# A change to a kernel

A Trainium2 kernel in Tile. Each change is traced through the code before it is run; then its result is given, and at the end why.

## The kernel

This version passes the check below. Parts that the changes do not touch are left out, as marked.

~~~python
from contextlib import ExitStack, nullcontext
import concourse.bass as bass
import concourse.tile as tile
from concourse import bass_isa, mybir
from concourse._compat import with_exitstack
from concourse.masks import make_identity
F32 = mybir.dt.float32
F32R = mybir.dt.float32r
BF16 = mybir.dt.bfloat16
U8 = mybir.dt.uint8
AF = mybir.ActivationFunctionType
ALU = mybir.AluOpType
AX = mybir.AxisListType
PSUM = bass.MemoryType.PSUM
P = 128
BN_EPS = 1e-6
LN_EPS = 1e-5
NEG_BIG = -9000000000000000.0
TINY = 1e-30
(G_ENC, B_ENC, MB_ENC, MG_ENC, MBETA_ENC, MB_DEC, MG_DEC, MBETA_DEC, Q_B, K_B) = range(10)
NPRM = 10
@with_exitstack
# ... lines 23 to 47 left out
):
    nc = tc.nc
    N, F = x.shape
    H = w0.shape[1]
    C = F // P
    NT = (N + P - 1) // P
    NFULL = N // P
    BLOCKS = [(i * P, min(P, N - i * P)) for i in range(NT)]
    BANK = 512
    Q = 32
    REST = N - NFULL * P
    assert 0 < REST <= Q and C * Q == P
    const = ctx.enter_context(tc.tile_pool(name="const", bufs=1))
    big = ctx.enter_context(tc.tile_pool(name="big", bufs=1))
    small = ctx.enter_context(tc.tile_pool(name="small", bufs=4))
    ident = const.tile([P, P], F32, name="ident")
    make_identity(nc, ident)
    prm_sb = const.tile([P, NPRM, C], F32, name="prm_sb")
    rdeg = const.tile([P, NT], F32, name="rdeg")
    ones = const.tile([P, P], F32, name="ones")
    nc.vector.memset(ones, 1.0)
    quarters = const.tile([P, C, Q], F32, name="quarters")
# ... lines 70 to 78 left out
    def rows_tile(name):
        return big.tile([P, NT, F], F32, tag="rows", name=name)
    def load_weight(pool, w, name):
        t = pool.tile([P, C, F], F32, tag=name, name=name)
        nc.sync.dma_start(t, w.rearrange("(c p) o -> p c o", p=P))
        return t
    def load_row(pool, v, name):
        t = pool.tile([P, F], F32, tag=name, name=name)
        nc.sync.dma_start(t, v.partition_broadcast(P))
        return t
    def inv_std(dst, var, eps):
        nc.vector.tensor_scalar(dst, var, eps, None, ALU.add)
        nc.scalar.activation(dst, dst, AF.Sqrt)
        nc.vector.reciprocal(dst, dst)
    def row_stats(y, n):
        st = small.tile([P, 6], F32, tag="ln_st", name="ln_st")
        nc.vector.bn_stats(st[:n], y)
        mv = small.tile([P, 2], F32, tag="ln_mv", name="ln_mv")
        nc.vector.bn_aggr(mv[:n], st[:n])
        rstd = small.tile([P, 1], F32, tag="ln_rstd", name="ln_rstd")
        inv_std(rstd[:n], mv[:n, 1:2], LN_EPS)
        return mv[:n, 0:1], rstd[:n]
    def layer_norm(dst, y, n):
        mean, rstd = row_stats(y, n)
        nc.vector.tensor_scalar(dst, y, mean, rstd, ALU.subtract, ALU.mult)
    def project_rows(ps, xt, w, n):
        for c in range(C):
            nc.tensor.matmul(ps[:n], xt[:, c, :n], w[:, c, :], start=(c == 0), stop=(c == C - 1))
    NHALF, HB, HP = 2, 3, 2
    HW = 2 * ((N + 3) // 4)
    assert HW <= HB * BANK and NT * P - N < P and NT % 2 == 0
    HSPAN = [(k * HW, min(HW, N - k * HW)) for k in range(NHALF)]
    BW = 2 * ((HW + 2 * HB - 1) // (2 * HB))
    HCH = [[(q * BW, min(BW, w - q * BW)) for q in range(HB)] for _, w in HSPAN]
    CHUNKS = [(h0 + q0, w) for (h0, _), ch in zip(HSPAN, HCH) for q0, w in ch]
    NCH = len(CHUNKS)
    PIECES = [(0, P), (P, CHUNKS[0][1] - P)] + CHUNKS[1:]
    SQ = 4
    SW = 2 * ((HW + 2 * SQ - 1) // (2 * SQ))
    SCH = [[(q * SW, min(SW, w - q * SW)) for q in range(SQ)] for _, w in HSPAN]
    BIG, GUARD = 1.0e30, 1.0 + 2.0**-21
    ORDER = list(range(NT // 2)) + [NT - 1] + list(range(NT // 2, NT - 1))
    ALONE, LAST = 3, 2
    assert ORDER.index(NT - 1) % 2 == ALONE % 2 == NT % 2 + 1
    KEPT = [(8, 11, 14, 18), (1, 4, 7, 9, 11, 14, 17, 20)]
    KEPT = [[ORDER[k] for k in places] for places in KEPT]
    zeros = const.tile([P, NT, NHALF], F32, name="zeros")
    nc.vector.memset(zeros, 0.0)
    dram = ctx.enter_context(tc.tile_pool(name="dram", bufs=1, space=bass.MemoryType.DRAM))
    adj_d = dram.tile([N, N], F32, name="adj_d")
    mqk_d = dram.tile([C, P, C, P], F32, name="mqk_d")
    wqT_d = dram.tile([P, C, P], F32, name="wqT_d")
    wkT_d = dram.tile([P, C, F], F32, name="wkT_d")
    qscale = float(1.0 / F**0.5)
    uq = const.tile([P, C], F32, name="uq")
    feats = ExitStack()
    pf = feats.enter_context(tc.tile_pool(name="feat", bufs=1, side="right"))
    with ExitStack() as l0:
        p0 = l0.enter_context(tc.tile_pool(name="l0", bufs=1))
        kept_d = {
            (hf, p, jt): dram.tile([P, HP, HW], F32, name=f"kept_{hf}_{p}_{jt}")
# ... lines 140 to 144 left out
        f1_d = dram.tile([H, N], F32, name="f1_d")
        SR = SQ * SW // 17
        assert SR <= P and SR * 17 == SQ * SW
        sum_d = dram.tile([H, NHALF, SQ, SW], F32, name="sum_d")
        rs_d = dram.tile([H, NHALF, SQ, SW], F32, name="rs_d")
        def feat_tile(name):
            return pf.tile([P, C, N], F32, tag="feat", name=name)
        ones32 = p0.tile([P, 32], F32, name="ones32")
        nc.vector.memset(ones32, 1.0)
        f2h = p0.tile([P, NT, H], F32, name="f2h")
        nc.vector.memset(f2h[:, NT - 1, :], 0.0)
        HR = (HB - 1) * Q + REST
        def copies(rows):
            for r in range(1, HB):
                nc.gpsimd.dma_start(rows[r * Q : r * Q + REST], rows[:REST])
        bm1 = p0.tile([P, C], F32, name="bm1")
        w0T_sb = p0.tile([P, H, P], F32, name="w0T_sb")
        xw = rows_tile("xw")
        xT_sb = feat_tile("xT_sb")
        def load_mlp(w, name):
            t = pf.tile([P, C, F], F32, tag="mlp_w", name=name)
            nc.sync.dma_start(t, w.rearrange("(c p) o -> p c o", p=P))
            return t
        def project(att, psum):
            held = pf.tile([P, C, F], F32, tag="mlp_w", name="held").rearrange("p c f -> p (c f)")
            w0x = held[:, : H * (P + 2)].rearrange("p (h e) -> p h e", h=H)
            v12 = att.tile([P, H, 2], F32, tag="v12", name="v12", bufs=1)
# ... lines 172 to 175 left out
            for ci, (c0, w) in enumerate(CHUNKS):
# ... lines 177 to 182 left out
                if HB <= ci and len(blocks) < 2:
                    j0 = P * len(blocks)
                    a = att.tile([P, HW], F32, tag="a", name="a", bufs=4)
                    nc.sync.dma_start(a[:, : HSPAN[0][1]], adjT[j0 : j0 + P, : HSPAN[0][1]])
                    blocks.append(a)
            nc.sync.dma_start(prm_sb, prm)
            pv = psum.tile([P, H, 2], F32, tag="psm0", name="pv")
# ... lines 190 to 196 left out
            stage, *f1b = [
                att.tile([P, HW], F32, tag="f1b", name=name, bufs=HP + 1)
                for name in ["f1_rows"] + ["f1b"] * HP
            ]
            def f1_rows(ci, dst):
                c0, w = CHUNKS[ci]
                pf = psum.tile([P, BANK], F32, tag=f"psm{ci % 2}", name="pf")
                for h in range(H):
                    nc.tensor.matmul(
                        pf[32 * h : 32 * h + 32, :w],
                        wv1[:, h, :],
                        xT_sb[:, h, c0 : c0 + w],
                        start=True,
                        stop=True,
                    )
                nc.vector.tensor_copy(dst[:, :w], pf[:, :w])
# ... lines 213 to 220 left out
            def values_of(jt):
                j0, n = BLOCKS[jt]
                pxw = psum.tile([P, H // HP, BANK], F32, tag=f"po{jt % HB}", name="pxw")
# ... lines 224 to 244 left out
            AT_ONCE = NT - 5
            for jt in range(AT_ONCE):
                values_of(jt)
            def rest(step):
                with tc.issue_after(step.ins):
                    for jt in range(AT_ONCE, NT):
                        values_of(jt)
                    for ci in range(HB, NCH):
                        c0, w = CHUNKS[ci]
                        f1c = att.tile([P, BW], F32, tag="rs", name="f1c")
                        f1_rows(ci, f1c)
                        nc.gpsimd.dma_start(f1_d[:, c0 : c0 + w], f1c[0 : 32 * H : 32, :w])
                    copies(xw[:, NT - 1, :])
                    copies(f2h[:, NT - 1, :])
                    nc.vector.tensor_scalar(bm1, prm_sb[:, MB_DEC, :], 1.0, None, ALU.subtract)
            return f1b, blocks, spread, rest
        def spread_sums(att, hf, p):
            w = HSPAN[hf][1]
            t = att.tile([P, HP, HW], F32, tag="rb", name="rb", bufs=1)
            src = rs_d[HP * p : HP * (p + 1), hf]
            even = (SQ - 1) * SW
            for k in range(HP):
# ... lines 267 to 270 left out
                nc.sync.dma_start(
                    t[:, k, even:w],
                    src[k, SQ - 1, SW - (w - even) :].partition_broadcast(P),
                )
            return t
        def attention_pass(values, first, att, psum, finish, f1b=None, blocks=(), spread=None, rest=None, taken={}):
            def count(hf, jt, att, a=None):
                h0, w = HSPAN[hf]
                j0, n = BLOCKS[jt]
                if a is None:
                    a = att.tile([P, HW], F32, tag="a", name="a", bufs=3)
                    nc.sync.dma_start(a[:n, :w], adj_d[j0 : j0 + n, h0 : h0 + w])
                z = att.tile([P, HW], U8, tag="z", name="z", bufs=1)
                nc.vector.tensor_scalar(
                    z[:n, :w],
                    a[:n, :w],
                    -0.5 * BIG,
                    None,
                    ALU.is_lt,
                    ALU.add,
                    accum_out=zeros[:n, jt, hf : hf + 1],
                )
            def form(hf, p, jt, att, prepare, f1b, tv):
                h0, w = HSPAN[hf]
                j0, n = BLOCKS[jt]
                src = adjT if prepare else adj_d
                if prepare and hf == 0 and jt < len(blocks):
                    a = blocks[jt]
                else:
                    a = att.tile([P, HW], F32, tag="a", name="a", bufs=4 if first else 3)
                    early = prepare and hf == 0 and jt < len(blocks) + 2
                    with tc.issue_after(spread.ins) if early else nullcontext():
                        loads.append(
                            nc.sync.dma_start(a[:n, :w], src[j0 : j0 + n, h0 : h0 + w])
                        )
                if n < P:
                    for r in range(HB):
                        if r > 0:
                            nc.sync.dma_start(
                                a[r * Q : r * Q + n, :w], src[j0 : j0 + n, h0 : h0 + w]
                            )
                        if r + 1 < HB:
                            nc.sync.dma_start(
                                a[r * Q + n : (r + 1) * Q, :w], src[: Q - n, h0 : h0 + w]
                            )
                    n = HR
                if prepare:
                    z = att.tile([P, HW], F32, tag="z", name="z", bufs=1)
                    nc.vector.tensor_scalar(z[:n, :w], a[:n, :w], 0.0, None, ALU.is_equal)
                    nc.vector.scalar_tensor_tensor(
                        a[:n, :w], z[:n, :w], -BIG, a[:n, :w], ALU.mult, ALU.add
                    )
                    m = BLOCKS[jt][1]
                    nc.gpsimd.dma_start(adj_d[j0 : j0 + m, h0 : h0 + w], a[:m, :w])
                turn = opening.get(jt) if prepare and hf == 0 else None
                for k in range(HP):
                    h = HP * p + k
                    with tc.issue_after(turn.ins) if turn else nullcontext():
                        tanh = nc.scalar.activation(
                            tv[:, k, :],
                            f1b[k][:n, :w],
                            AF.Tanh,
                            bias=f2h[:n, jt, h : h + 1],
                            scale=0.5,
                        )
                ab = a[:n, :w].unsqueeze(1).to_broadcast([n, HP, w])
                step = nc.vector.scalar_tensor_tensor(tv, tv, GUARD, ab, ALU.add, ALU.mult)
                exp = nc.scalar.activation(tv, tv, AF.Exp, scale=0.5)
                if not opening:
                    opening[1] = tanh
                if len(opening) < 4:
                    opening[len(opening) + 1] = exp
                if not first and p == (jt in KEPT[0]):
                    with tc.issue_after(step.ins):
                        count(hf, jt, att, a)
                return step
            def sum_tiles():
                return [
                    psum.tile([P, BANK], F32, tag=f"psm{k}", name="psm", bufs=1) for k in range(HP)
                ]
# ... lines 351 to 354 left out
            for hf, (h0, w) in enumerate(HSPAN):
                for p in range(H // HP):
                    prepare = first and p == 0
                    if f1b is None or not prepare or hf > 0:
# ... lines 359 to 362 left out
                        if first:
                            f1b = [
                                att.tile([P, HW], F32, tag="f1b", name="f1b", bufs=HP + 1)
# ... lines 366 to 370 left out
                        else:
                            both = att.tile([P, HP, HW], F32, tag="f1b", name="f1b", bufs=2)
# ... lines 373 to 377 left out
                    if first and rest is None:
                        sums = sum_tiles()
                    before = None
                    for place, jt in enumerate(ORDER):
                        n = BLOCKS[jt][1]
                        if place > (3 if first else 0) and later:
                            later.pop(0)()
                        t = att.tile([P, HP, HW], F32, tag="t", name="t", bufs=4)
                        tv = t[:n, :, :w]
                        kept = kept_d.get((hf, p, jt))
                        if kept is None or first:
                            rows = n if n == P else HR
                            with ExitStack() as order:
                                for ins in taken.values() if place == 2 else ():
                                    order.enter_context(tc.issue_after(ins.ins))
                                step = form(hf, p, jt, att, prepare, f1b, t[:rows, :, :w])
                            if rest is not None:
                                rest(step)
                                rest = None
                                sums = sum_tiles()
                            if kept is not None:
                                nc.gpsimd.dma_start(kept[:n, :, :w], tv)
                        else:
                            for r in range(0, P if n == P else HB * Q, P if n == P else Q):
                                nc.sync.dma_start(t[r : r + n, :, :w], kept[:n, :, :w])
                            if p == 0 and jt in KEPT[1]:
                                count(hf, jt, att)
                        if po is None:
                            both = [
                                psum.tile([P, HP, BANK], F32, tag=f"po{q}", name="po", bufs=1)
                                for q in range(HB)
                            ]
                            po = [both[q][:, k, :] for k in range(HP) for q in range(HB)]
                        for k in range(HP):
                            h = HP * p + k
                            for q, (q0, qw) in enumerate(HCH[hf]):
                                r = 0 if n == P else q * Q
                                nc.tensor.matmul(
                                    po[HB * k + q][:, :qw],
                                    values[r : r + n, jt, h * P : (h + 1) * P],
                                    t[r : r + n, k, q0 : q0 + qw],
# ... lines 419 to 421 left out
                        if not first:
                            continue
                        if prepare or not ALONE <= place < NT - LAST:
                            whole, m = [t[:, k, :] for k in range(HP)], n
                        elif n < P:
                            m = P
                            for k in range(HP):
                                nc.vector.tensor_tensor(
                                    whole[k][:n, :w], whole[k][:n, :w], tv[:, k, :], ALU.add
                                )
                        elif before is None:
                            before = t
                            continue
                        else:
                            whole, m = [], P
                            for k, tag in enumerate(("z", "pair")):
                                both = att.tile([P, HW], F32, tag=tag, name="pair", bufs=1)
# ... lines 439 to 457 left out
        def elu(pool, ps, w, bias=None, less=-1.0, dst=None, last=False):
            r = pool.tile([P, BW], F32, tag="elu_r", name="elu_r", bufs=4)[:, :w]
            m = pool.tile([P, BW], F32, tag="elu_m", name="elu_m", bufs=2)[:, :w]
# ... lines 461 to 464 left out
            if last:
                ready = small.tile([P, 1], F32, tag="ready", name="ready")
# ... lines 467 to 471 left out
        def stats_tile(name, k):
            return p0.tile([P, C, k, 6], F32, tag=name, name=name)
        def batch_scale(stats, gamma, name, more=0):
            mv = pf.tile([P, C, 2], F32, name=f"{name}_mv")
            for c in range(C):
                k = stats.shape[2] - (more if c + 1 < C else 0)
                nc.vector.bn_aggr(mv[:, c, :], stats[:, c, :k].rearrange("p k s -> p (k s)"))
            scale = pf.tile([P, C], F32, name=f"{name}_scale")
            inv_std(scale, mv[:, :, 1], BN_EPS)
            nc.vector.tensor_tensor(scale, scale, prm_sb[:, gamma, :], ALU.mult)
            return scale, mv[:, :, 0]
        ready = [None]
        def batch_shift(scale, mean, beta, name):
            shift = pf.tile([P, C], F32, name=f"{name}_shift")
            nc.vector.tensor_tensor(shift, mean, scale, ALU.mult)
            ready[0] = nc.vector.tensor_tensor(shift, prm_sb[:, beta, :], shift, ALU.subtract)
            return shift
# ... lines 489 to 504 left out
        bias = p0.tile([P, 2, C], F32, name="enc_bias")
        with (
            tc.tile_pool(name="att_a", bufs=2) as att,
            tc.tile_pool(name="ps_a", bufs=1, space=PSUM) as psum,
        ):
# ... lines 510 to 513 left out
            def keep(hf, p, po, sums):
# ... lines 515 to 524 left out
                sm = [att.tile([P, BW], F32, tag="rs", name="sm") for _ in range(HP)]
                if not final:
# ... lines 527 to 533 left out
                    few = att.tile([SR, HP, 17], F32, tag="few", name="few", bufs=1)
# ... lines 535 to 540 left out
                    def scaled(k, r, counted):
                        h = HP * p + k
                        q0, qw = SCH[hf][r]
                        dst = ft[:, h, h0 + q0 : h0 + q0 + qw]
                        if not counted:
                            nc.vector.tensor_tensor(dst, dst, rb[:, k, q0 : q0 + qw], ALU.mult)
                        else:
                            nc.vector.bn_stats(stats[:, h, SQ * hf + r, :], dst)
                    return [
                        lambda k=k, r=r, counted=counted: scaled(k, r, counted)
                        for k in range(HP)
                        for r in range(SQ)
                        for counted in (False, True)
                    ]
                sel = att.tile([P, HW], F32, tag="a", name="sel", bufs=4)
                for r in range(SQ):
                    nc.vector.tensor_copy(
                        sel[:, r * P : (r + 1) * P],
                        ident[:, 32 * r : 32 * r + 1].to_broadcast([P, P]),
                    )
                for k in range(HP):
# ... lines 562 to 565 left out
                    for r, (q0, qw) in enumerate(SCH[hf]):
                        pb = psum.tile(
# ... lines 568 to 587 left out
            for name, w in (("wq", wq), ("wk", wk)):
                for part in range(2):
                    tag = "z" if len(raws) == 3 else "a"
                    t = att.tile([P, HW], F32, tag=tag, name=name, bufs=1 if tag == "z" else 4)
# ... lines 592 to 599 left out
            for k, wt in enumerate((wqT, wkT)):
                for o in range(C):
                    slot = o % 2
                    tp = psum.tile([P, BANK], F32, tag=f"psm{slot}", name="tp_w", bufs=1)
# ... lines 604 to 611 left out
        with (
            tc.tile_pool(name="att_c", bufs=1) as att,
            tc.tile_pool(name="ps_c", bufs=1, space=PSUM) as psum,
        ):
            mqk = emb[:, NT - 3 * C : NT - 2 * C, :]
            def merged(c):
                ps = psum.tile([P, F], F32, tag="misc", name="ps_m", bufs=2)
                for o in range(C):
                    nc.tensor.matmul(
                        ps,
                        wqT[:, o, c * P : (c + 1) * P],
                        wkT[:, o, :],
                        start=(o == 0),
                        stop=(o == C - 1),
                    )
                nc.scalar.activation(mqk[:, c, :], ps, AF.Copy, scale=qscale)
# ... lines 628 to 630 left out
            pm = small_product(
                psum.tile([P, F], F32, tag="misc", name="ps_shift", bufs=2),
# ... lines 633 to 656 left out
            pu = small_product(
                psum.tile([P, F], F32, tag="misc", name="ps_u", bufs=2),
# ... lines 659 to 664 left out
            for ci, (c0, w) in enumerate(CHUNKS):
                pss = []
                for o in range(C):
                    if o % HP == 0:
                        slot = (C * ci + o) // HP % HB
                        pair = psum.tile([P, HP, BANK], F32, tag=f"po{slot}", name="ps_mlp")
# ... lines 671 to 689 left out
                while turned < NT and sum(BLOCKS[turned]) <= c0 + w:
                    j0, n = BLOCKS[turned]
                    tp = psum.tile([P, C, P], F32, tag="misc", name="tp_emb", bufs=2)
# ... lines 693 to 726 left out
            def load_x(x_held, ci):
                c0, w = PIECES[ci]
                nc.sync.dma_start(
                    x_held[ci], xT[:, c0 : c0 + w].rearrange("(c p) j -> p c j", p=P)
                )
            def decode(hf, p, po, rb):
                h0, w = HSPAN[hf]
                if p == 0:
                    linked = att.tile([P, HW], BF16, tag="linked", name="linked")
# ... lines 736 to 743 left out
                def take(k, q):
                    h = HP * p + k
                    q0, qw = HCH[hf][q]
                    nc.vector.scalar_tensor_tensor(
                        t[:, h, q0 : q0 + qw],
                        po[HB * k + q][:, :qw],
                        scale2[:, h : h + 1],
                        rb[:, k, q0 : q0 + qw],
                        ALU.mult,
                        ALU.mult,
                    )
                def shifted(k, q):
                    h = HP * p + k
                    q0, qw = HCH[hf][q]
                    y = t[:, h, q0 : q0 + qw]
                    nc.vector.scalar_tensor_tensor(
                        y, y, shift2[:, h : h + 1], linked[:, q0 : q0 + qw], ALU.add, ALU.mult
                    )
                def turn(k, q):
                    h = HP * p + k
                    q0, qw = HCH[hf][q]
                    y = t[:, h, q0 : q0 + qw]
                    ps = po[HB * k + q]
                    if not final:
                        ps = psum.tile([P, BANK], F32, tag="misc", name="ps_y", bufs=2)
                    nc.tensor.matmul(ps[:, :qw], w0T_sb[:, h, :], y, start=True, stop=True)
                    elu(att, ps[:, :qw], qw, dst=y)
                def mlp(q, o, st, wide, part=None):
# ... lines 772 to 776 left out
                    ps = psum.tile([P, BANK], F32, tag="misc", name="ps_dec", bufs=2)
# ... lines 778 to 786 left out
                    if wide:
                        if o == 0:
                            st["r"] = att.tile([P, HP, HW], F32, tag="t", name="r_dec", bufs=4)
# ... lines 790 to 801 left out
                    def add(dst, y, r, o, nth):
                        nc.vector.tensor_tensor(dst, y, r, ALU.add)
                        nc.vector.bn_stats(stats[:, o, nth, :], dst)
# ... lines 805 to 816 left out
                def after(k, q):
                    shifted(k, q)
                    turn(k, q)
# ... lines 820 to 832 left out
                def begin(q):
                    for k in range(HP):
                        take(k, q)
                    for k in range(HP):
                        shifted(k, q)
                def turns(q):
                    for k in range(HP):
                        turn(k, q)
# ... lines 841 to 863 left out
                rest = [
                    att.tile([P, HP, HW], F32, tag="t", name=name, bufs=4).rearrange(
# ... lines 866 to 872 left out
                w1_sb = pf.tile([P, C, F], F32, tag="mlp_w", name="w1_sb")
# ... lines 874 to 893 left out
        dsum = small.tile([P, NT], F32, tag="dsum", name="dsum")
# ... lines 895 to 900 left out
    with (
        tc.tile_pool(name="l1", bufs=1) as p1,
        tc.tile_pool(name="l1ps", bufs=2, space=PSUM) as psum,
        ExitStack() as main,
    ):
        hid_hi = p1.tile([P, NT, F], F32R, name="hid_hi")
        hid_lo = p1.tile([P, NT, F], F32R, name="hid_lo")
        nc.gpsimd.memset(hid_hi[:, NT - 1, :].bitcast(F32), 0.0)
        work = main.enter_context(tc.tile_pool(name="l1w", bufs=2))
        with tc.tile_pool(name="l1a", bufs=1) as pre:
# ... lines 911 to 914 left out
            for ci, (c0, w) in enumerate(PIECES):
# ... lines 916 to 925 left out
                while turned < NT and sum(BLOCKS[turned]) <= c0 + w:
                    it = turned
                    i0, n = BLOCKS[it]
                    tp = psum.tile([P, C, P], F32, tag="po0", name="tp_out")
                    for c in range(C):
                        nc.tensor.transpose(tp[:n, c, :], ot[:, c, i0 : i0 + n], ident)
                    ps = psum.tile([P, F], F32, tag="po1", name="ps_hid")
# ... lines 933 to 935 left out
                    less = small.tile([P, 1], F32, tag="less", name="less")
                    nc.vector.tensor_scalar(less[:n], mean, rstd, -1.0, ALU.mult, ALU.mult)
                    nc.scalar.activation(xs[:n, it, :], rows, AF.Identity, bias=less[:n], scale=rstd)
                    full = pre.tile([P, F], F32, tag="full", name="full")
# ... lines 940 to 953 left out
        pw2 = l2_weights.enter_context(tc.tile_pool(name="l2wt", bufs=1, side="right"))
        G = 4
        later = []
        for g in range(0, NT, G):
# ... lines 958 to 965 left out
            pos = {
                it: psum.tile([P, F], F32, tag=f"po{it - g}", name="ps_nb", bufs=1 + (it - g < 2))
                for it in group
            }
            for jt, (j0, m) in enumerate(BLOCKS):
# ... lines 971 to 973 left out
                raw = work.tile([P, G * P], F32, tag="raw", name="raw", bufs=5)
                a = work.tile([P, G * P], F32R, tag="at", name="at", bufs=3)
# ... lines 976 to 1003 left out
    featp = ctx.enter_context(tc.tile_pool(name="featp", bufs=1))
    GROUP = 3
    lonely = NT % GROUP == 1
    GROUPS = [list(range(g, min(g + GROUP, NT))) for g in range(0, NT - lonely, GROUP)]
    if lonely:
        GROUPS[-1].append(NT - 1)
    GSPAN = [(g[0] * P, sum(BLOCKS[it][1] for it in g)) for g in GROUPS]
    GW = max(w for _, w in GSPAN)
    GB = max(len(g) for g in GROUPS)
    def key_tile(name):
        t = featp.tile([P, C, NFULL * P + Q], F32, tag="keys", name=name)
        nc.vector.memset(t[:, :, N:], 0.0)
        return t
    def transpose_block(psum, dst, it, copy):
        n = BLOCKS[it][1]
        tp = psum.tile([P, C, P], F32, tag="tp", name="tp")
        for c in range(C):
            nc.tensor.transpose(
                tp[:, c, :n], xs[:n, it, c * P : (c + 1) * P], ident[:n, :n]
            )
        copy(dst, tp[:, :, :n])
    def project_wide(psum, w, xt, width, put):
        for o in range(C):
            ps = psum.tile([P, BANK], F32, tag="tp", name="ps_wide")
            for c in range(C):
                nc.tensor.matmul(
                    ps[:, :width],
                    w(c, o),
                    xt(c),
                    start=(c == 0),
                    stop=(c == C - 1),
                )
            put(o, ps[:, :width])
    AHEAD = 3
    def softmax_layer(
        att, psum, later, keys, values, query, score, weigh, finish, after=None, sums=None
    ):
        mirror = after is None
        HOME = {it: gi for gi, group in enumerate(GROUPS) for it in group}
        def key_order(gi):
            late = list(range(NFULL // 2)) + [NT - 1] + list(range(NFULL // 2, NFULL))
            if not mirror:
                return late if gi else list(range(NFULL - 1)) + [NT - 1, NFULL - 1]
            early = [jt for jt in late if HOME[jt] < gi]
            late = [jt for jt in late if HOME[jt] >= gi]
            place = {jt: (k + 0.5) / len(early) for k, jt in enumerate(early)}
            place |= {jt: (k + 0.5) / len(late) for k, jt in enumerate(late)}
            return sorted(place, key=place.get)
        kept = {
            (g, gi): dram.tile([GSPAN[gi][1], GSPAN[g][1]], F32, name=f"scores_{g}_{gi}")
# ... lines 1054 to 1057 left out
        def last_values():
            t = att.tile([P, F], F32, tag="values4", name="values4", bufs=1)
            for c in range(C):
                nc.gpsimd.dma_start(t[c * Q : c * Q + REST], values[:REST, NT - 1, :])
            values4.append(t)
        def load_a(gi, jt):
            c0, w = GSPAN[gi]
            j0, m = BLOCKS[jt]
            a = att.tile([P, GW], F32, tag="a", name="a_cols", bufs=5)
            if m < P:
                nc.vector.memset(a, 0.0)
            for r in range(0, P, P if m == P else Q):
                nc.sync.dma_start(a[r : r + m, :w], adjT[j0 : j0 + m, c0 : c0 + w])
            return a
        def load_kept(gi, jt):
            g = HOME[jt]
            src = kept[g, gi][:, j_in(jt)]
            s = att.tile([P, GB, P], F32, tag="sm", name="s_kept", bufs=3)
            full = sum(BLOCKS[it][1] == P for it in GROUPS[gi])
            nc.sync.dma_start(
                s[:, :full, :], src[: full * P].rearrange("(b p) j -> p b j", p=P)
            )
            for b in range(full, len(GROUPS[gi])):
                n = BLOCKS[GROUPS[gi][b]][1]
                nc.sync.dma_start(s[:n, b, :], src[b * P : b * P + n])
            return s
        def j_in(jt):
            b = jt - GROUPS[HOME[jt]][0]
            return slice(b * P, b * P + BLOCKS[jt][1])
        def one_score(st, k):
# ... lines 1088 to 1091 left out
            ps = psum.tile([P, BANK], F32, tag="ps_s", name="ps_s")
# ... lines 1093 to 1099 left out
            elif m == P:
# ... lines 1101 to 1117 left out
                if after_own:
                    s = att.tile([P, GROUP * P], F32, tag="sraw", name="s_own", bufs=3)
# ... lines 1120 to 1123 left out
            else:
                parts = psum.tile([P, BANK], F32, tag="tp", name="ps_parts")
# ... lines 1126 to 1133 left out
            e = att.tile([P, GW], F32, tag="e", name="e", bufs=NT + AHEAD + 2)
# ... lines 1135 to 1137 left out
            if mirror and HOME[jt] > gi:
                s = att.tile([P, GROUP * P], F32, tag="sraw", name="s_raw", bufs=3)
# ... lines 1140 to 1143 left out
            if k == 1:
                st["mx"] = att.tile([P, GW], F32, tag="mx", name="mx", bufs=1)
# ... lines 1146 to 1151 left out
        def spread_max(st):
# ... lines 1153 to 1156 left out
            tp = psum.tile([P, C, P], F32, tag="tp", name="tp_mx")
            nm = small.tile([P, GB], F32, tag="nm", name="nm")
            dg = att.tile([P, GB, P], F32, tag="dg", name="dg", bufs=1)
# ... lines 1160 to 1177 left out
            pb = psum.tile([P, BANK], F32, tag="tp", name="pb")
# ... lines 1179 to 1190 left out
            st["nmax"] = att.tile([P, GW], F32, tag="nmax", name="nmax", bufs=2)
            nc.scalar.copy(st["nmax"][:, :w], pb[:, :w])
        def one_exp(st, k):
# ... lines 1194 to 1199 left out
            if k == 0:
                st["acc"] = att.tile([P, GW], F32, tag="acc", name="acc", bufs=2)
# ... lines 1202 to 1207 left out
        def one_sum(st, k):
# ... lines 1209 to 1212 left out
            if k == 0:
                st["po"] = [
                    psum.tile([P, F], F32, tag=f"po{(GROUP * gi + b) % C}", name="po", bufs=1)
                    for b in range(C if after is not None else len(GROUPS[gi]))
                ]
            def product(out, lhsT, rhs):
                nc.tensor.matmul(out, lhsT, rhs, start=(k == 0), stop=(k == NT - 1))
# ... lines 1220 to 1237 left out
            if NT - 1 in GROUPS[gi]:
                waiting = st.setdefault("waiting", [])
                waiting.append((e, jt))
                if len(waiting) == C or k == NT - 1:
                    for c, (e, jt) in enumerate(waiting):
                        m = BLOCKS[jt][1]
                        nth = k + 1 - len(waiting) + c
# ... lines 1245 to 1252 left out
        def end(st):
# ... lines 1254 to 1260 left out
            pr = psum.tile([P, BANK], F32, tag="tp", name="pr")
# ... lines 1262 to 1270 left out
            rs = small.tile([P, GB], F32, tag="rs", name="rs")
            for b, it in enumerate(GROUPS[gi]):
                n = BLOCKS[it][1]
                nc.vector.reciprocal(rs[:n, b : b + 1], pr[:n, b : b + 1])
                if after is None and it == NT - 1:
                    po = att.tile([P, F], F32, tag="values4", name="po4", bufs=1)
                    nc.scalar.copy(po, st["po"][b])
                    ps = psum.tile([P, F], F32, tag="tp", name="ps_po4")
# ... lines 1279 to 1286 left out
                if it == NT - 1:
                    held = []
                    def project_parts(b=b):
                        ps = psum.tile([P, F], F32, tag="tp", name="ps_o4")
# ... lines 1291 to 1298 left out
                        po = att.tile([P, F], F32, tag="values4", name="po4", bufs=1)
                        nc.scalar.copy(po, ps)
                        held.append(po)
                    def project_sum(b=b, it=it, n=n):
                        ps = psum.tile([P, F], F32, tag="tp", name="ps_o")
                        nc.tensor.matmul(
                            ps[:n], quarters[:, Q - REST : Q], held[0], start=True, stop=True
                        )
                        finish(it, ps[:n], rs[:n, b : b + 1])()
# ... lines 1308 to 1310 left out
                def project(b=b, it=it, n=n):
                    ps = psum.tile([P, F], F32, tag="tp", name="ps_o")
                    for c in range(C):
                        nc.tensor.matmul(
                            ps[:n],
                            oT[:, c, b * P : b * P + n],
                            after()[:, c, :],
                            start=(c == 0),
                            stop=(c == C - 1),
                        )
                    finish(it, ps[:n], rs[:n, b : b + 1])()
# ... lines 1322 to 1324 left out
        def score_step(t):
            gi, k = divmod(t, NT)
            if k == 0:
                states[gi] = {"gi": gi, "e": [], "q": query(gi), "order": key_order(gi)}
            one_score(states[gi], k)
            if k == 0 and gi > 0:
                spread_max(states[gi - 1])
            if t == total - 1:
                spread_max(states[gi])
        def sum_step(t):
            gi, k = divmod(t, NT)
            if t == 0:
                last_values()
                one_exp(states[0], 0)
            if t + 1 < total:
                one_exp(states[(t + 1) // NT], (t + 1) % NT)
            one_sum(states[gi], k)
            if k == NT - 1:
                end(states.pop(gi))
# ... lines 1344 to 1346 left out
    store = l2_values.enter_context(tc.tile_pool(name="store", bufs=1))
    sup = store.tile([P, NT, F], F32, name="sup")
    natt = const.tile([P, NT], F32, name="natt")
    nc.vector.memset(natt, -3.0e38)
    with (
        tc.tile_pool(name="l2w", bufs=2) as work,
        tc.tile_pool(name="l2ps", bufs=4, space=PSUM) as psum,
    ):
        for gi, group in enumerate(GROUPS):
# ... lines 1356 to 1358 left out
            xt = work.tile([P, C, GW], F32, tag="xt", name="xt_g")
# ... lines 1360 to 1369 left out
            for b, it in enumerate(group):
                n = BLOCKS[it][1]
                ps = psum.tile([P, F], F32, tag="pr", name="ps_sup")
# ... lines 1373 to 1381 left out
                xn = work.tile([P, F], F32, tag="xn", name="xn")
# ... lines 1383 to 1392 left out
        m1 = small.tile([P, 1], F32, tag="m1", name="m1")
        nc.vector.tensor_reduce(m1, natt, AX.X, ALU.max)
        m2 = small.tile([P, 1], F32, tag="m2", name="m2")
        nc.gpsimd.partition_all_reduce(m2, m1, P, bass_isa.ReduceOp.max)
        nc.vector.tensor_scalar(m2, m2, -1.0, None, ALU.mult)
        s1 = small.tile([P, 1], F32, tag="s1", name="s1")
        nc.scalar.activation(natt, natt, AF.Exp, bias=m2, accum_out=s1)
        s2 = small.tile([P, 1], F32, tag="s2", name="s2")
# ... lines 1401 to 1404 left out
    with (
        tc.tile_pool(name="att", bufs=2) as att,
        tc.tile_pool(name="att_ps", bufs=2, space=PSUM) as psum,
    ):
        neg_big = att.tile([P, 1], F32, name="neg_big", bufs=1)
        nc.vector.memset(neg_big, NEG_BIG)
        later = []
        def masked(e, ps, a):
            nc.scalar.activation(a, a, AF.Identity, bias=neg_big[: a.shape[0]], scale=1.0e30)
            nc.vector.scalar_tensor_tensor(e, a, NEG_BIG, ps, ALU.max, ALU.min)
        def times_adj(e, a):
            nc.vector.tensor_tensor(e, e, a, ALU.mult)
        def finish2(it, po, rs):
            i0, n = BLOCKS[it]
            y = xs[:n, it, :]
            nc.vector.tensor_tensor(rs, rs, natt[:n, it : it + 1], ALU.mult)
            nc.vector.scalar_tensor_tensor(y, po, rs, y, ALU.mult, ALU.add)
            def rest():
                layer_norm(y, y, n)
                transpose_block(psum, hT[:, :, i0 : i0 + n], it, nc.scalar.copy)
            return rest
# ... lines 1426 to 1435 left out
        )
        def room(first, blocks, *shape):
            t = sup[:, first : first + blocks, :].rearrange("p t f -> p (t f)")
            size = 1
            for d in shape:
                size *= d
            t = t[:, :size]
            return t.rearrange("p (c w) -> p c w", c=shape[0]) if len(shape) > 1 else t
        weights = {}
        def weights3():
            mqk = []
            for o in range(C):
                if o + 1 < C:
                    t = att.tile([P, GB, P], F32, tag="sm", name=f"mqk{o}", bufs=3)
                    nc.sync.dma_start(t[:, :C, :], mqk_d[o])
                    mqk.append([t[:, c, :] for c in range(C)])
                else:
                    mqk.append([])
                    for c in range(0, C, 2):
                        t = att.tile([P, GROUP * P], F32, tag="sraw", name=f"mqk{o}", bufs=3)
# ... lines 1456 to 1461 left out
        def values3():
            wv_sb = room(8, 4, C, F)
            nc.sync.dma_start(wv_sb, wv.rearrange("(c p) o -> p c o", p=P))
            bv_sb = room(12, 1, F)
            nc.sync.dma_start(bv_sb, bv.partition_broadcast(P))
            weights.update(wv=wv_sb, bv=bv_sb)
# ... lines 1468 to 1480 left out
        def biased(e, ps, a):
            nc.vector.scalar_tensor_tensor(e, a, 2.0, ps, ALU.mult, ALU.add)
        def finish3(it, po, rs):
            i0, n = BLOCKS[it]
            y = room(17 + it % 4, 1, F)
            nc.gpsimd.tensor_tensor(y[:n], xs[:n, it, :], weights["bv"][:n], ALU.add)
            nc.vector.scalar_tensor_tensor(y[:n], po, rs, y[:n], ALU.mult, ALU.add)
            def rest():
                layer_norm(y[:n], y[:n], n)
                queue = nc.sync if it in GROUPS[-1] else nc.gpsimd
                queue.dma_start(out[i0 : i0 + n, :], y[:n])
            return rest
# ... lines 1493 to 1530 left out
    def cols(v):
        return np.asarray(v).reshape(4, 128).T
# ... lines 1533 to 1568 left out
def kernel(**inputs):
# ... lines 1570 to 1574 left out
    for name, a in _laid_out(inputs).items():
        a = np.ascontiguousarray(a)
        arrays[f"in_{name}_dram"] = a
        args.append(
            nc.dram_tensor(
# ... lines 1580 to 1582 left out
    args.append(
        nc.dram_tensor("out_0_dram", inputs["x"].shape, F32, kind="ExternalOutput").ap()
# ... lines 1585 to 1590 left out
~~~

## The check

Each version is built for the chip and then run in the instruction-level simulator with its race detector on. The run must end, and the outputs must be finite and agree with the reference within bounds. A version can fail by a data race, a semaphore race, a deadlock, NaN or inf, wrong values, a read of memory that it has not written, or a refusal by the build. The simulator fills memory that was never written with NaN and refuses most reads of bytes that still belong to an earlier tile. Tile gives a tile its slot at its first write; tiles of one tag take their slots in the order in which the code first writes them, while other ready work may be reordered; a deadlock over slots is found when the kernel is built. The race detector takes semaphore waits and drains, with what follows from them, as order. Queue order serves between TensorE's matmuls and transposes, except in the row-tile case below; on another engine it does not order a compute instruction's write after an earlier compute instruction's read, whatever the distance. It also counts as data races, when nothing orders them, two engines on one PSUM bank and 32-partition quadrant, reads included; two matmuls from different row tiles of one tiling mode into one bank and quadrant; and two Pool instructions in which different Q7 cores both read or both write the same 16 partitions, the cores being counted from each operand's start partition. A wait on an engine's compute instruction covers its earlier compute instructions. Most reads of SBUF or PSUM bytes last written under another tensor's name are refused, padding included.

## Change 1, to the kernel above

~~~diff
--- before.py
+++ after.py
@@ -113,6 +113,7 @@
     CHUNKS = [(h0 + q0, w) for (h0, _), ch in zip(HSPAN, HCH) for q0, w in ch]
     NCH = len(CHUNKS)
     PIECES = [(0, P), (P, CHUNKS[0][1] - P)] + CHUNKS[1:]
+    FEW = [[(q * Q, h0 + q0 + qw - BW, BW - qw, q0, qw) for q, (q0, qw) in enumerate(ch)] for (h0, _), ch in zip(HSPAN, HCH)]
     SQ = 4
     SW = 2 * ((HW + 2 * SQ - 1) // (2 * SQ))
     SCH = [[(q * SW, min(SW, w - q * SW)) for q in range(SQ)] for _, w in HSPAN]
@@ -122,6 +123,7 @@
     assert ORDER.index(NT - 1) % 2 == ALONE % 2 == NT % 2 + 1
     KEPT = [(8, 11, 14, 18), (1, 4, 7, 9, 11, 14, 17, 20)]
     KEPT = [[ORDER[k] for k in places] for places in KEPT]
+    assert all(NT - 1 in kept for kept in KEPT)
     zeros = const.tile([P, NT, NHALF], F32, name="zeros")
     nc.vector.memset(zeros, 0.0)
     dram = ctx.enter_context(tc.tile_pool(name="dram", bufs=1, space=bass.MemoryType.DRAM))
@@ -182,7 +184,7 @@
                     nc.sync.dma_start(w0x[:, :, :P], w0)
                 if HB <= ci and len(blocks) < 2:
                     j0 = P * len(blocks)
-                    a = att.tile([P, HW], F32, tag="a", name="a", bufs=4)
+                    a = att.tile([P, HB * BW], F32, tag="a", name="a", bufs=4)
                     nc.sync.dma_start(a[:, : HSPAN[0][1]], adjT[j0 : j0 + P, : HSPAN[0][1]])
                     blocks.append(a)
             nc.sync.dma_start(prm_sb, prm)
@@ -278,7 +280,7 @@
                 h0, w = HSPAN[hf]
                 j0, n = BLOCKS[jt]
                 if a is None:
-                    a = att.tile([P, HW], F32, tag="a", name="a", bufs=3)
+                    a = att.tile([P, HB * BW], F32, tag="a", name="a", bufs=3)
                     nc.sync.dma_start(a[:n, :w], adj_d[j0 : j0 + n, h0 : h0 + w])
                 z = att.tile([P, HW], U8, tag="z", name="z", bufs=1)
                 nc.vector.tensor_scalar(
@@ -297,22 +299,29 @@
                 if prepare and hf == 0 and jt < len(blocks):
                     a = blocks[jt]
                 else:
-                    a = att.tile([P, HW], F32, tag="a", name="a", bufs=4 if first else 3)
+                    a = att.tile([P, HB * BW], F32, tag="a", name="a", bufs=4 if first else 3)
                     early = prepare and hf == 0 and jt < len(blocks) + 2
                     with tc.issue_after(spread.ins) if early else nullcontext():
-                        loads.append(
-                            nc.sync.dma_start(a[:n, :w], src[j0 : j0 + n, h0 : h0 + w])
+                        if n == P:
+                            loads.append(
+                                nc.sync.dma_start(a[:n, :w], src[j0 : j0 + n, h0 : h0 + w])
+                            )
+                few = n < P
+                if few:
+                    w = BW
+                    for r, c0, *_ in FEW[hf]:
+                        load = nc.sync.dma_start(
+                            a[r : r + n, :w], src[j0 : j0 + n, c0 : c0 + w]
                         )
-                if n < P:
-                    for r in range(HB):
-                        if r > 0:
-                            nc.sync.dma_start(
-                                a[r * Q : r * Q + n, :w], src[j0 : j0 + n, h0 : h0 + w]
-                            )
-                        if r + 1 < HB:
-                            nc.sync.dma_start(
-                                a[r * Q + n : (r + 1) * Q, :w], src[: Q - n, h0 : h0 + w]
-                            )
+                        end = min(r + Q, HR)
+                        if end > r + n:
+                            nc.sync.dma_start(a[r + n : end, :w], src[: Q - n, c0 : c0 + w])
+                        nc.sync.dma_start(
+                            a[r:end, w : (1 + HP) * w].rearrange("p (k c) -> p k c", k=HP),
+                            f1_d[HP * p : HP * (p + 1), c0 : c0 + w].partition_broadcast(end - r),
+                        )
+                    loads.append(load)
+                    f1b = [a[:, (1 + k) * w : (2 + k) * w] for k in range(HP)]
                     n = HR
                 if prepare:
                     z = att.tile([P, HW], F32, tag="z", name="z", bufs=1)
@@ -321,7 +330,14 @@
                         a[:n, :w], z[:n, :w], -BIG, a[:n, :w], ALU.mult, ALU.add
                     )
                     m = BLOCKS[jt][1]
-                    nc.gpsimd.dma_start(adj_d[j0 : j0 + m, h0 : h0 + w], a[:m, :w])
+                    if few:
+                        for r, _, off, q0, qw in FEW[hf]:
+                            nc.gpsimd.dma_start(
+                                adj_d[j0 : j0 + m, h0 + q0 : h0 + q0 + qw],
+                                a[r : r + m, off : off + qw],
+                            )
+                    else:
+                        nc.gpsimd.dma_start(adj_d[j0 : j0 + m, h0 : h0 + w], a[:m, :w])
                 turn = opening.get(jt) if prepare and hf == 0 else None
                 for k in range(HP):
                     h = HP * p + k
@@ -383,23 +399,22 @@
                         if place > (3 if first else 0) and later:
                             later.pop(0)()
                         t = att.tile([P, HP, HW], F32, tag="t", name="t", bufs=4)
-                        tv = t[:n, :, :w]
+                        rows, width = (n, w) if n == P else (HR, BW)
+                        tv = t[:rows, :, :width]
                         kept = kept_d.get((hf, p, jt))
                         if kept is None or first:
-                            rows = n if n == P else HR
                             with ExitStack() as order:
                                 for ins in taken.values() if place == 2 else ():
                                     order.enter_context(tc.issue_after(ins.ins))
-                                step = form(hf, p, jt, att, prepare, f1b, t[:rows, :, :w])
+                                step = form(hf, p, jt, att, prepare, f1b, tv)
                             if rest is not None:
                                 rest(step)
                                 rest = None
                                 sums = sum_tiles()
                             if kept is not None:
-                                nc.gpsimd.dma_start(kept[:n, :, :w], tv)
+                                nc.gpsimd.dma_start(kept[:rows, :, :width], tv)
                         else:
-                            for r in range(0, P if n == P else HB * Q, P if n == P else Q):
-                                nc.sync.dma_start(t[r : r + n, :, :w], kept[:n, :, :w])
+                            nc.sync.dma_start(tv, kept[:rows, :, :width])
                             if p == 0 and jt in KEPT[1]:
                                 count(hf, jt, att)
                         if po is None:
@@ -411,24 +426,44 @@
                         for k in range(HP):
                             h = HP * p + k
                             for q, (q0, qw) in enumerate(HCH[hf]):
-                                r = 0 if n == P else q * Q
+                                r, _, off, *_ = (0, 0, q0) if n == P else FEW[hf][q]
                                 nc.tensor.matmul(
                                     po[HB * k + q][:, :qw],
                                     values[r : r + n, jt, h * P : (h + 1) * P],
-                                    t[r : r + n, k, q0 : q0 + qw],
+                                    t[r : r + n, k, off : off + qw],
                                     start=(place == 0),
                                     stop=(place == NT - 1),
                                 )
                         if not first:
+                            continue
+                        if prepare and n < P:
+                            for k in range(HP):
+                                for quarter, (q0, qw) in enumerate(SCH[hf]):
+                                    lo, hi = q0 + qw - SW, q0 + qw
+                                    for r, _, off, p0, pw in FEW[hf]:
+                                        x, y = max(lo, p0), min(hi, p0 + pw)
+                                        if x < y:
+                                            nc.tensor.matmul(
+                                                sums[k][
+                                                    32 * quarter : 32 * quarter + 32,
+                                                    x - lo : y - lo,
+                                                ],
+                                                ones32[r : r + n],
+                                                t[r : r + n, k, off + x - p0 : off + y - p0],
+                                                start=False,
+                                                stop=False,
+                                            )
                             continue
                         if prepare or not ALONE <= place < NT - LAST:
                             whole, m = [t[:, k, :] for k in range(HP)], n
                         elif n < P:
                             m = P
                             for k in range(HP):
-                                nc.vector.tensor_tensor(
-                                    whole[k][:n, :w], whole[k][:n, :w], tv[:, k, :], ALU.add
-                                )
+                                for r, _, off, q0, qw in FEW[hf]:
+                                    sums_of = whole[k][r : r + n, q0 : q0 + qw]
+                                    nc.vector.tensor_tensor(
+                                        sums_of, sums_of, t[r : r + n, k, off : off + qw], ALU.add
+                                    )
                         elif before is None:
                             before = t
                             continue
@@ -552,7 +587,7 @@
                         for r in range(SQ)
                         for counted in (False, True)
                     ]
-                sel = att.tile([P, HW], F32, tag="a", name="sel", bufs=4)
+                sel = att.tile([P, HB * BW], F32, tag="a", name="sel", bufs=4)
                 for r in range(SQ):
                     nc.vector.tensor_copy(
                         sel[:, r * P : (r + 1) * P],
@@ -588,7 +623,8 @@
             for name, w in (("wq", wq), ("wk", wk)):
                 for part in range(2):
                     tag = "z" if len(raws) == 3 else "a"
-                    t = att.tile([P, HW], F32, tag=tag, name=name, bufs=1 if tag == "z" else 4)
+                    width = HW if tag == "z" else HB * BW
+                    t = att.tile([P, width], F32, tag=tag, name=name, bufs=1 if tag == "z" else 4)
                     t = t[:, : half * F].rearrange("p (c o) -> p c o", c=half)
                     nc.sync.dma_start(
                         t,
~~~

### Trace

1. Hunks in order.
   - `FEW` is new: per half, tuples (start row, first source column, offset, q0, qw).
   - `assert all(NT - 1 in kept for kept in KEPT)` is new.
   - Tag `a` tiles grow from `HW` to `HB * BW` columns: `blocks`, `count`, `form`, `sel`, and the wq/wk staging.
   - `form` for the short block loads three column chunks of `adjT`/`adj_d` into three row quarters of `a`, and rows of `f1_d` into the rest of `a`. `w`, `n` and `f1b` are rebound.
   - The `adj_d` write-back goes chunk by chunk.
   - In `attention_pass`, `tv` for the short block is `t[:HR, :, :BW]`, and `kept` is stored and loaded in that form.
   - The `po` matmuls read at `off`.
   - A new block of matmuls goes into `sums[k]` (tags `psm0`, `psm1`) for `prepare and n < P`.
   - The DVE add into `whole` goes by chunk.

2. Numbers. N is not printed. `KEPT` places reach 20, so NT ≥ 21; NT must be even, and the assert on ORDER needs NT//2 odd, so NT is 22, 26 and so on. `room(17 + it % 4, ...)` reaches block 20 of `sup`, which suits 22. A working value is NT = 22, with REST = 20 (N = 2708) to make it concrete. Then HW = 2·677 = 1354, BW = 2·226 = 452, HCH = (0,452), (452,452), (904,450), SW = 2·170 = 340, SCH = (0,340), (340,340), (680,340), (1020,334), and HR = 64 + 20 = 84. ORDER puts block 21 at place 11. Both KEPT lists hold 11, so the new assert holds.

3. FEW for half 0 is (0, 0, 0, 0, 452), (32, 452, 0, 452, 452), (64, 902, 2, 904, 450). The last chunk is shifted left by 2 so that all are 452 wide; column `off` = 2 is source column 904. For half 1, 1354 is added to each source column and the last chunk ends at 2708 = N. In bounds.

4. Is `a` fully written before the reads over 84 rows? r = 0 writes rows 0–19 and, since end = 32, rows 20–31 from `src[:12]`. r = 32 writes 32–51 and 52–63. r = 64 has end = min(96, 84) = 84, so no filler is needed. The f1 loads cover rows 0–31, 32–63 and 64–83 in columns 452 to (1+2)·452 = 1356 = HB·BW. The ops read `a[:84, :452]` and `f1b[k][:84, :452]`. This closes.

5. Who writes `f1_d` before block 21 reads it? `rest(step)` at place 0 writes columns of chunks 3 to 5 with `nc.gpsimd.dma_start(f1_d[:, c0 : c0 + w], ...)`, ahead in the code of place 11. Chunks 0 to 2 are not printed: the writer is in the omitted part of `project`, and nothing is guessed there. `f2h` padding rows come from `memset(f2h[:, NT - 1, :], 0.0)` and the copies rows from `copies(f2h[:, NT - 1, :])`. No fault found in printed lines.

6. `adj_d` write-back: `a[64:84, 2:452]` goes to columns 904–1353, matching the 450 width; the three writes cover 0–1353. Pass p = 1 reads `adj_d` at columns 902–1353 and rows `[:12]`, written by block 0 in the prepare pass. Tile tracks the DRAM tile. Closed.

7. `kept`: stores [84, 2, 452], loads the same shape into `t`. In the later pass the assert ensures that block 21 is held in both KEPT lists, which is what lets `form` be skipped there. The key comprehension is left out, so this goes no further.

8. `po` matmuls. q = 0 reads rows 0–19, q = 1 rows 32–51, q = 2 rows 64–83, each at its `off`. Each q writes `po[HB * k + q]`, a 512-column fp32 slice, which is one bank. So every bank sees a single 32-row tile among these. No two row tiles meet there.

9. The DVE adds for p = 1: `whole[k][r : r + n, ...]` and `t[r : r + n, ...]` start in the same quadrant (0, 32, 64), so both SBUF inputs agree in quadrant. Chunk columns match 904 ↔ off 2. Closed.

10. New sums matmuls, p = 0, place 11, k = 0. Output is `sums[k][32 * quarter : 32 * quarter + 32, x - lo : y - lo]`; operands are `ones32[r : r + n]` and `t[r : r + n, k, ...]`.
    - quarter 0: lo, hi = 0, 340. Only chunk 0 overlaps: x = 0, y = 340, r = 0.
    - quarter 1: lo, hi = 340, 680. Chunk 0 gives 340–452 with r = 0, output columns 0–111. Chunk 1 gives 452–680 with r = 32, output columns 112–339.
    - quarter 2: 680–1020. Chunk 1 gives 680–904 with r = 32; chunk 2 gives 904–1020 with r = 64.
    - quarter 3: lo = 1014, hi = 1354. Chunk 2 alone, r = 64, t columns from 2 + 110 = 112.
    Values: each column is added once and at the place that `hi - SW` implies. `start=False` falls after place 0, and places after 11 still follow. Arithmetic is right.

11. Do two row tiles meet in one bank and quadrant? In quarter 1 the two matmuls both write PSUM partitions 32–63 of the `psm0` bank. The first has operands starting at partition 0 with K = 20, the second at partition 32 with K = 20; both have M = 32. So both are 32×32 tiles of the same mode, at rows 0 and 32, column 32. Disjoint columns do not help: the Trainium skill's PSUM page says that different row tiles may not access the same PSUM bank at the same time, that software must synchronise them, and that two such writes into one bank × quadrant raise the collision or give silently wrong sums.

12. Does anything order them? They are adjacent in the innermost loop, on one engine, with no instruction of another engine between. Both read the same `t` (finished by the same `exp`) and the same `ones32`, so any wait the second carries is for the same producers, not for the first matmul. Program order on TensorE is the only relation, and the check says queue order serves there except across row tiles. The same pair arises in quarter 2 (r = 32 and r = 64), and again for k = 1 and for half 1.

13. Does this depend on the guessed N? With 4 quarters against 3 chunks the inner boundaries BW and 2·BW (about 1/3 and 2/3 of HW) lie strictly inside quarters 1 and 2 for any N. So the overlap is structural. The replaced code used `whole, m = [t[:, k, :] ...], n` with rows from 0 only, hence one row tile.

14. Build and space: a tag `a` tile grows 8 bytes per partition. Operand starts 0, 32, 64 are legal row tiles and the outputs at 32·quarter are legal column tiles. No printed line shows a refusal.

15. Weighing: steps 3 to 9 close on printed lines. Step 11 is certain on any schedule that keeps the adjacent matmuls unsynchronised, and nothing printed adds a wait. The forecast is a data race on the `sums` PSUM banks at block 21 of the first prepare pass, between row tiles 0 and 32 in quadrant 1.

Verdict before the run: it fails with a data race (chance of passing: 5 in 100).

### Result

The version failed with a data race.

~~~text
PsumBankConflict: PSUM bank conflict (core 0): PE WRITE(psm_385) and the earlier PE WRITE(psm_385) both use PSUM bank 0, partitions 32-63, and nothing orders them: the earlier instruction is PE instruction #278 and engine PE is only synchronized with PE instructions through #228. PSUM collision: two Tensor Engine matmuls from different row tiles (stationary operands at SBUF partitions 0 and 32, tiling mode 32x32) write the same PSUM bank quadrant (partitions 32-63 and 32-63) without ordering. The PE array runs different row tiles of one tiling mode concurrently; on trn2 this is NRT error 1004 (PSUM_COLLISION) at 4 or more fp32 columns per matmul and silently wrong sums at 1-2 columns.
Prior Instruction I-681 :  PE Matmult out=[dt.float32@psm_385_set+16384:[[512, 32], [1, 112]]] in=[dt.float32@t_653_set+340:[[2708, 20], [1, 112]], dt.float32@ones32_128_set:[[32, 20], [1, 32]]] start_tensor_calc=False stop_tensor_calc=False tile_size=(32, 32) tile_position=(0, 32) 
Current Instruction I-682 :  PE Matmult out=[dt.float32@psm_385_set+16496:[[512, 32], [1, 228]]] in=[dt.float32@t_653_set+86656:[[2708, 20], [1, 228]], dt.float32@ones32_128_set+1024:[[32, 20], [1, 32]]] start_tensor_calc=False stop_tensor_calc=False tile_size=(32, 32) tile_position=(32, 32) 
~~~

## Trying a fix

Steps 10 to 12 found this fault. PE instructions I-681 and I-682 write `psm_385`, bank 0, partitions 32-63: quarter 1, 112 columns from row tile 0 and 228 from row tile 32. A repair must leave one row tile per quadrant; adding the pieces into the next full block does so without new SBUF.

~~~diff
--- before.py
+++ after.py
@@ -395,4 +395,5 @@
                         sums = sum_tiles()
                     before = None
+                    short = None
                     for place, jt in enumerate(ORDER):
                         n = BLOCKS[jt][1]
@@ -438,21 +439,15 @@
                             continue
                         if prepare and n < P:
+                            short = t
+                            continue
+                        if short is not None:
+                            m = BLOCKS[NT - 1][1]
                             for k in range(HP):
-                                for quarter, (q0, qw) in enumerate(SCH[hf]):
-                                    lo, hi = q0 + qw - SW, q0 + qw
-                                    for r, _, off, p0, pw in FEW[hf]:
-                                        x, y = max(lo, p0), min(hi, p0 + pw)
-                                        if x < y:
-                                            nc.tensor.matmul(
-                                                sums[k][
-                                                    32 * quarter : 32 * quarter + 32,
-                                                    x - lo : y - lo,
-                                                ],
-                                                ones32[r : r + n],
-                                                t[r : r + n, k, off + x - p0 : off + y - p0],
-                                                start=False,
-                                                stop=False,
-                                            )
-                            continue
+                                for r, _, off, q0, qw in FEW[hf]:
+                                    sums_of = t[r : r + m, k, q0 : q0 + qw]
+                                    nc.vector.tensor_tensor(
+                                        sums_of, sums_of, short[r : r + m, k, off : off + qw], ALU.add
+                                    )
+                            short = None
                         if prepare or not ALONE <= place < NT - LAST:
                             whole, m = [t[:, k, :] for k in range(HP)], n
~~~

The next block in `ORDER` is full, so its usual sums matmuls carry both blocks. Its `po` matmuls stand before the adds, and Tile orders the DVE writes after those reads and before the sums. Both add inputs start in one quadrant. The short tile holds its `t` slot one place longer, which four slots should bear. No SBUF is added. The remaining risk lies in left-out sums code or in a later fault that this race hid. Chance of passing: 80 in 100.

The patched version passed the check.

The pass confirms the cause and that the adds fit the four `t` slots; the patched version was not run on a chip. It cures the fault, but gives up the short block's own sums matmuls: the next block's sums wait for DVE adds. That they consume `t` rests on left-out lines. "A repair must leave one row tile per quadrant" is too strong: a wait between the two matmuls, or separate banks, would also remove the hazard.

## Why change 1 failed

Queue order does not serve between TensorE writes from different row tiles of one tiling mode into one bank and quadrant. The stated check, the message and the Trainium skill's PSUM page all give this rule.

The hazard is real on a chip: the page measures error 1004 at four or more columns. The chip case was not run. The old kernel took this block's sums with `whole, m = ..., n`; the consuming lines are left out, so its row tile likely began at 0.

The trace in hindsight. The forecast was right. Steps 10 to 12 decided it: the overlap arithmetic, the row tiles 0 and 32, and the missing order. The row stride 2·1354 = 2708 in `t`, the K of 20 and the second operand offset 86656 = 32·2708 also settle the assumed N = 2708 and REST = 20 of step 2.

One sentence of step 10 is false as worded: not each column is added once, since columns 1014 to 1019 go into quarter 2 (680 to 1019) and again into quarter 3 (1014 to 1353). These are different output partitions, so no output element gets a column twice, and the forecast does not rest on it. The chunk-to-quarter table of step 10 holds, quarter 2's second pair included.

Steps 5 and 7 rested partly on left-out lines (chunks 0 to 2 of `f1_d`, the `kept_d` keys), so the words of step 15 that steps 3 to 9 close on printed lines say too much. The patched version's pass shows no fault at those two steps. Step 13's closing words on the old sums use the left-out consumer, which the patched version does not run on the short block's own tile in that pass.

To carry over. When matmuls of one tiling mode take their operands from different row tiles, work out which of them write the same PSUM bank and quadrant, since disjoint columns and program order do not protect them from each other. Such a pair can be cured by a wait or an explicit drain between the two, by another bank or quadrant for one of them, or by one row tile for both.
